# A change to a kernel

A Trainium2 kernel in raw Bass. Each change is traced through the code before it is run; then its result is given, and at the end why.

## The inputs

From the reference program:

~~~python
kernel_name = 'mk_adaln_d1_jaxref_r8_1b7f66'
_drawn_inputs = setup_inputs
def setup_inputs(seed: int=0):
    np.random.seed(seed)
    _w = jnp.asarray
    def _L0_attn_setup():
        import jax, jax.numpy as jnp
        import numpy as np
        B, T, C = (2, 256, 128)
        DIM, H = (128, 16)
        HD = DIM // H
        key = jax.random.key(seed)
        ks = jax.random.split(key, 6)
        s_in = 1.0 / np.sqrt(C)
        s_proj = 1.0 / np.sqrt(DIM)
        return {'x': jax.random.normal(ks[0], (B, T, C), dtype=jnp.float32), 'Wqkv': jax.random.normal(ks[1], (C, 3 * DIM), dtype=jnp.float32) * s_in, 'bqkv': jnp.zeros((3 * DIM,), dtype=jnp.float32), 'r_sigma': jnp.float32(0.1), 'Wproj': jax.random.normal(ks[2], (DIM, C), dtype=jnp.float32) * s_proj, 'bproj': jnp.zeros((C,), dtype=jnp.float32)}
    _L0_attn_in = _L0_attn_setup()
    def _L0_ffn_setup():
        import jax, jax.numpy as jnp
        import numpy as np
        B, T, D_IN, D_OUT = (4, 256, 128, 128)
        N_EXPERTS, N_ACTIVE = (8, 2)
        key = jax.random.key(seed)
        k1, k2, k3, k4, k5 = jax.random.split(key, 5)
        s_in = 1.0 / np.sqrt(D_IN)
        x = jax.random.normal(k1, (B, T, D_IN), dtype=jnp.float32)
        w_router = jax.random.uniform(k2, (N_EXPERTS, D_IN), jnp.float32, -s_in, s_in)
        b_router = jax.random.uniform(k3, (N_EXPERTS,), jnp.float32, -s_in, s_in)
        w_experts = jax.random.uniform(k4, (N_EXPERTS, D_OUT, D_IN), jnp.float32, -s_in, s_in)
        b_experts = jax.random.uniform(k5, (N_EXPERTS, D_OUT), jnp.float32, -s_in, s_in)
        return {'x': x, 'w_router': w_router, 'b_router': b_router, 'w_experts': w_experts, 'b_experts': b_experts}
    _L0_ffn_in = _L0_ffn_setup()
    _L0_c = _w((lambda *s: np.random.randn(*s).astype(np.float32) * 0.05)(16, 128))
    _L0_wmod = _w((lambda *s: np.random.randn(*s).astype(np.float32) * 0.05)(128, 6 * 128) * 128 ** (-0.5))
    _d = {'L0_attn_x': _L0_attn_in['x'], 'L0_attn_Wqkv': _L0_attn_in['Wqkv'], 'L0_attn_bqkv': _L0_attn_in['bqkv'], 'L0_attn_r_sigma': _L0_attn_in['r_sigma'], 'L0_attn_Wproj': _L0_attn_in['Wproj'], 'L0_attn_bproj': _L0_attn_in['bproj'], 'L0_ffn_w_router': _L0_ffn_in['w_router'], 'L0_ffn_b_router': _L0_ffn_in['b_router'], 'L0_ffn_w_experts': _L0_ffn_in['w_experts'], 'L0_ffn_b_experts': _L0_ffn_in['b_experts'], 'L0_c': _L0_c, 'L0_wmod': _L0_wmod}
    _x0 = _d['L0_attn_x']
    _d['L0_attn_x'] = jax.random.normal(jax.random.fold_in(jax.random.key(seed), 1), (16, 256, 128), dtype=_x0.dtype)
    del _x0
    return _d
def setup_inputs(seed=0):
    import zlib
    import numpy as np
    out = dict(_drawn_inputs(seed))
    spreads = {'L0_attn_bqkv': (0.0, 0.1), 'L0_attn_bproj': (0.0, 0.614)}
    factors = {'L0_ffn_b_experts': 8.0}
    for name, (base, spread) in spreads.items():
        noise = np.random.default_rng([zlib.crc32(name.encode()), seed]).standard_normal(out[name].shape)
        drawn = base * np.exp(spread * noise) if base else spread * noise
        out[name] = jnp.asarray(drawn.astype(out[name].dtype))
    for name, factor in factors.items():
        out[name] = (out[name] * factor).astype(out[name].dtype)
    return out
~~~

## The kernel

This version passes the check below. Parts that the changes do not touch are left out, as marked.

~~~python
from contextlib import ExitStack
import concourse.bass as bass
from concourse import mybir
F32 = mybir.dt.float32
F32R = mybir.dt.float32r
U32 = mybir.dt.uint32
ALU = mybir.AluOpType
ACT = mybir.ActivationFunctionType
AX = mybir.AxisListType
LN_EPS = 1e-5
GATE_MIN = 0.25
WARM = 20
LOOK = 5
def adaln_block(nc, x, w_qkv, b_qkv, sigma, w_proj, b_proj, w_router, b_router, w_experts, b_experts, cond, w_mod, out):
    NB, T, C = x.shape
    P = 128
    NT = T // P
    NE = w_router.shape[0]
    HD = 8
    H = C // HD
    R = 4
    G = H // R
    ROWS = P // R
    VBLK = 160
# ... lines 25 to 30 stand in the diff
    xv = x.rearrange("b (p t) c -> b p (t c)", t=NT)
    ov = out.rearrange("b (p t) c -> b p (t c)", t=NT)
    cb_dram = nc.dram_tensor("cb_rows", [NB, NQKV], F32).ap()
    rb_dram = nc.dram_tensor("rb_rows", [NB, RB], F32).ap()
    fb_dram = nc.dram_tensor("fb_rows", [NB, NE * C], F32).ap()
    with ExitStack() as ctx:
        def sb(name, shape, dt=F32):
            return ctx.enter_context(nc.sbuf_tensor(name, shape, dt))
        def sem(name):
            return ctx.enter_context(nc.semaphore(name))
        scores = ctx.enter_context(nc.psum_tensor("scores", [P, R, NT * T], F32))
        att_ps = ctx.enter_context(nc.psum_tensor("att_ps", [P, 512], F32))
        work = [ctx.enter_context(nc.psum_tensor(f"work{i}", [P, 512], F32)) for i in range(3)]
        x_all = sb("x_all", [P, NB, NT * C])
        cb_all = sb("cb_all", [P, NB, NQKV])
# ... lines 46 to 51 stand in the diff
        we_lo = sb("we_lo", [P, NW], F32R)
        wproj_sb = sb("wproj_sb", [P, C])
        scale_col = sb("scale_col", [P, 2, NB])
        sig = sb("sig", [P, 3])
# ... lines 56 to 62 left out
        xn = sb("xn", [P, 2, NT * C])
        h1_hi = sb("h1_hi", [P, T], F32R)
        h1_lo = sb("h1_lo", [P, T], F32R)
        qk = sb("qk", [P, 2, NT, C])
        sq = sb("sq", [P, 2, NT, C])
        norms = sb("norms", [P, 2, NT * H])
# ... lines 69 to 72 left out
        o_hi = sb("o_hi", [P, T], F32R)
        o_lo = sb("o_lo", [P, T], F32R)
        wg = sb("wg", [P, C])
        wg_hi = sb("wg_hi", [P, 2, C], F32R)
        wg_lo = sb("wg_lo", [P, 2, C], F32R)
        x2n = sb("x2n", [P, 2, NT * C])
        h2_hi = sb("h2_hi", [P, 2, T], F32R)
        h2_lo = sb("h2_lo", [P, 2, T], F32R)
        logit = sb("logit", [P, NT, NE])
# ... lines 82 to 84 left out
        mask = sb("mask", [P, 2, NT, 2, NE])
        mask_t = sb("mask_t", [2 * NE, T], F32R)
        fb_b = sb("fb_b", [2 * NE, C], F32R)
        acc = sb("acc", [P, 2, NT, C])
        gated = sb("gated", [P, NT * C])
# ... lines 90 to 112 left out
        ld_x0 = sem("ld_x0")
# ... lines 114 to 116 left out
        rows_in = sem("rows_in")
# ... lines 118 to 125 left out
        ld_cb0 = sem("ld_cb0")
        ld_fb = sem("ld_fb")
# ... lines 128 to 133 stand in the diff
        c_den = sem("c_den")
        c_rec = sem("c_rec")
# ... lines 136 to 142 left out
        cb_sb = sem("cb_sb")
        sig_ok = sem("sig_ok")
# ... lines 145 to 157 left out
        ln1_bn = sem("ln1_bn")
        ln1_mv = sem("ln1_mv")
        ln1_ve = sem("ln1_ve")
        ln1_rstd = sem("ln1_rstd")
        xn_ok = sem("xn_ok")
        t1_ps = sem("t1_ps")
        t1_hi = sem("t1_hi")
        t1_ok = sem("t1_ok")
        qkv_ps = sem("qkv_ps")
# ... lines 167 to 173 stand in the diff
        qk_a = sem("qk_a")
        qk_b = sem("qk_b")
        exp_a = sem("exp_a")
        exp_b = sem("exp_b")
# ... lines 178 to 184 stand in the diff
        proj_ps = sem("proj_ps")
        x1_ok = sem("x1_ok")
# ... lines 187 to 191 left out
        h2_ps = sem("h2_ps")
        h2_hi_ok = sem("h2_hi_ok")
        h2_ok = sem("h2_ok")
        r_ps = sem("r_ps")
        logit_ok = sem("logit_ok")
        top_ok = sem("top_ok")
        topi_ok = sem("topi_ok")
        eq_ok = sem("eq_ok")
        mask_ok = sem("mask_ok")
        m_ps = sem("m_ps")
        m_sb = sem("m_sb")
        fbb_ok = sem("fbb_ok")
        b_ps = sem("b_ps")
        acc_init = sem("acc_init")
        f_ps = sem("f_ps")
        acc_step = sem("acc_step")
        gated_ok = sem("gated_ok")
        res_ok = sem("res_ok")
        stk_q = stk[:, 0:NT * H * ROWS].rearrange("p (h w) -> p h w", w=ROWS)
        stk_k = stk[:, NT * H * ROWS:2 * NT * H * ROWS].rearrange("p (h w) -> p h w", w=ROWS)
        stk_qk = stk[:, :].rearrange("p (a n) -> p a n", a=2)
# ... lines 213 to 228 stand in the diff
            eng.wait_ge(semaphore, value)
        def col(t, b):
            return t[:, bass.ds(b, 1)]
        @block.sync
        def _(sp):
            sp.dma_start(c_sb[:, 0, :], cond).then_inc(ld_c, 16)
            sp.dma_start(w_mod_sb[:, :], w_mod).then_inc(ld_mod, 16)
            sp.dma_start(x_all[:, 0:2, :], xv[0:2].rearrange("b p n -> p b n")).then_inc(ld_x0, 16)
            sp.dma_start(sig[:, 0:1], sigma.partition_broadcast(P)).then_inc(ld_sig, 16)
# ... lines 238 to 241 left out
            sp.wait_ge(cb_sb, 1)
            sp.dma_start(cb_dram, cb16[:, :]).then_inc(st_cb, 16)
            sp.wait_ge(st_cb, 16)
            sp.dma_start(cb_all[:, 0:2, :], cb_dram[0:2].partition_broadcast(P)).then_inc(ld_cb0, 16)
# ... lines 246 to 254 left out
            sp.dma_start(rb_all[:, 0:LOOK, :], rb_dram[0:LOOK].partition_broadcast(P)).then_inc(rows_in, 16)
            sp.dma_start(cb_all[:, 2:LOOK, :], cb_dram[2:LOOK].partition_broadcast(P)).then_inc(rows_in, 16)
            def store(b):
# ... lines 258 to 269 stand in the diff
        @block.gpsimd
        def _(pool):
            nc.gpsimd.memset(ident[:, :], 0.0).then_inc(ident_z, 1)
            nc.gpsimd.memset(lo_rows[:, :], 0.0).then_inc(ident_z, 1)
            pool.wait_ge(ident_z, 2)
            nc.gpsimd.affine_select(out=ident[:, :], in_=ident[:, :], compare_op=ALU.not_equal, fill=1.0, base=0,
                                    pattern=[[-1, P]], channel_multiplier=1).then_inc(ident_ok, 1)
            nc.gpsimd.affine_select(out=lo_rows[:, :], in_=lo_rows[:, :], compare_op=ALU.is_ge, fill=-1.0, base=NE - 1,
                                    pattern=[[0, 1]], channel_multiplier=-1).then_inc(const_ok, 1)
            nc.gpsimd.memset(expo[:, :], -0.5).then_inc(expo_ok, 1)
            nc.gpsimd.memset(eps[:, :], LN_EPS).then_inc(expo_ok, 1)
            nc.gpsimd.memset(stk[:, :].bitcast(F32), 0.0).then_inc(const_ok, 1)
            nc.gpsimd.memset(vpad[:, :, :, :, :].rearrange("p a t r n -> p (a t r n)"), 0.0).then_inc(const_ok, 1)
            nc.gpsimd.iota(slot_e[:, :, :, :], [[0, NT], [0, 2], [1, NE]], base=0, channel_multiplier=0,
                           allow_small_or_imprecise_dtypes=True).then_inc(const_ok, 1)
            pool.wait_ge(const_ok, 4)
            nc.gpsimd.memset(stk_q[:, :, NQ + 2:NQ + 4].bitcast(F32), 1.0).then_inc(const_ok, 1)
            nc.gpsimd.memset(stk_k[:, :, NQ:NQ + 2].bitcast(F32), 1.0).then_inc(const_ok, 1)
            def rsqrt(n, b, bn, ve_ok, done):
                wait_apart(pool, bn, b + 1)
                nc.gpsimd.tensor_tensor(ve[:, n, :], mv[:, n, :, 1], eps[:, :], ALU.add).then_inc(ve_ok, 1)
# ... lines 291 to 336 stand in the diff
            act.dma_start(wqkv_sb[:, :], w_qkv).then_inc(ld_qkv, 16)
            act.dma_start(bq16[:, :], b_qkv.partition_broadcast(NB)).then_inc(ld_bq, 16)
            act.dma_start(bp16[:, :], b_proj.partition_broadcast(NB)).then_inc(ld_bp, 16)
            for r in range(R):
                act.dma_start(wproj_sb[r * ROWS:(r + 1) * ROWS, :],
                              w_proj.rearrange("(g r d) n -> r g d n", g=G, r=R)[r]).then_inc(ld_proj, 16)
            act.dma_start(x_all[:, 2:LOOK, :], xv[2:LOOK].rearrange("b p n -> p b n")).then_inc(rows_in, 16)
            act.wait_ge(ld_c, 16)
            nc.scalar.activation(c_sb[:, 1, :], c_sb[:, 0, :], ACT.Exp, scale=-1.0).then_inc(c_exp, 1)
            act.wait_ge(ld_qkv, 16)
            nc.scalar.copy(wq_hi[:, :], wqkv_sb[:, :]).then_inc(wq_hi_ok, 1)
            def expert_weights():
                act.wait_ge(wet_ps, 1)
                nc.scalar.copy(we_t[:, 0:2 * 512], scores[:, 0:2, :].rearrange("p r n -> p (r n)"))
                nc.scalar.copy(we_t[:, NE * C:NW], scores[:, 2, 0:NE]).then_inc(wet_sb, 1)
                act.wait_ge(wet_sb, 1)
                nc.scalar.copy(we_hi[:, :], we_t[:, :]).then_inc(we_hi_ok, 1)
            def exp(k, g, half):
# ... lines 355 to 357 left out
                if not isinstance(n, int) or n >= NP:
                    act.wait_ge(pv_done, n - NP + 1)
                nc.scalar.activation(probs[:, g, 2 * half:2 * half + 2, :], scores[:, 2 * half:2 * half + 2, :], ACT.Exp).then_inc(done, 1)
            def stack_out(b, q, g, bank):
                act.wait_ge(st_ps, 4 * b + g + 1)
# ... lines 363 to 402 stand in the diff
            v = nc.vector
            dve.wait_ge(c_exp, 1)
            v.tensor_scalar(c_sb[:, 1, :], c_sb[:, 1, :], 1.0, None, ALU.add).then_inc(c_den, 1)
            dve.wait_ge(c_den, 1)
            v.reciprocal(c_sb[:, 2, :], c_sb[:, 1, :]).then_inc(c_rec, 1)
            dve.wait_ge(c_rec, 1)
# ... lines 409 to 414 stand in the diff
            v.tensor_scalar(scale_col[:, :, :], mod_cols[:, 1:4:2, :], 1.0, None, ALU.add).then_inc(mod_sb, 1)
            dve.wait_ge(wq_hi_ok, 1)
            v.tensor_tensor(wq_lo[:, :], wqkv_sb[:, :], wq_hi[:, :].bitcast(F32), ALU.subtract).then_inc(wq_ok, 1)
            dve.wait_ge(ld_sig, 16)
            v.tensor_scalar(sig[:, 1:2], sig[:, 0:1], 2.0, None, ALU.mult).then_inc(sig_ok, 1)
            v.tensor_scalar(sig[:, 2:3], sig[:, 0:1], -1.0, None, ALU.mult).then_inc(sig_ok, 1)
            dve.wait_ge(cb_ps, 1)
            dve.wait_ge(ld_bq, 16)
            v.tensor_tensor(cb16[:, :], work[2][0:NB, 0:NQKV], bq16[:, :], ALU.add).then_inc(cb_sb, 1)
# ... lines 424 to 428 left out
            v.scalar_tensor_tensor(g_up[:, :, :], gates, 0.0, g_up[:, :, :], ALU.is_ge, ALU.mult).then_inc(g_step, 1)
            v.scalar_tensor_tensor(g_down[:, :, :], gates, 0.0, g_down[:, :, :], ALU.is_lt, ALU.mult).then_inc(g_step, 1)
# ... lines 431 to 433 left out
            v.tensor_tensor(rb16[:, 2 * C:3 * C], g_up[:, 1, :], g_down[:, 1, :], ALU.add).then_inc(gates_ok, 1)
            dve.wait_ge(g_step, 5)
            v.tensor_tensor(rb16[:, C:2 * C], rb16[:, 0:C], bp16[:, :], ALU.mult).then_inc(gates_ok, 1)
            def ln_stats(n, b, bn):
                for t in range(NT):
                    i = v.bn_stats(stats[:, n, t, :], x_all[:, b, t * C:(t + 1) * C])
                i.then_inc(bn, 1)
            def ln_aggregate(n, mv_ok):
                for t in range(NT):
                    i = v.bn_aggr(mv[:, n, t, :], stats[:, n, t, :])
                i.then_inc(mv_ok, 1)
            def normalise(n, dst, b, ready, done):
                dve.wait_ge(ready, b + 1)
                for t in range(NT):
                    i = v.tensor_scalar(dst[:, t * C:(t + 1) * C], x_all[:, b, t * C:(t + 1) * C], mv[:, n, t, 0:1],
                                        rstd[:, n, t:t + 1], ALU.subtract, ALU.mult)
                i.then_inc(done, 1)
# ... lines 451 to 471 stand in the diff
                for e in range(EC):
                    for t in range(NT):
                        j = NT * (EC * c + e) + t
                        if j < NT:
                            dve.wait_ge(acc_init, b + 1)
                        else:
                            dve.wait_ge(acc_step, NT * NE * b + j - NT + 1)
                        v.scalar_tensor_tensor(acc[:, q, t, :], work[bank][:, (t * EC + e) * C:(t * EC + e + 1) * C],
                                               mask[:, q, t, 0, EC * c + e:EC * c + e + 1], acc[:, q, t, :],
# ... lines 481 to 565 stand in the diff
                    dve.wait_ge(fb_h_ok, 1)
                    v.scalar_tensor_tensor(fb_all[:, :, :], fb_h[:, :, :].bitcast(F32), lo_rows[:, 0:1], fb_f32[:, :, :],
                                           ALU.mult, ALU.add).then_inc(fb_ok, 1)
                if isinstance(k, int) and k == -1:
                    dve.wait_ge(we_hi_ok, 1)
                    v.tensor_tensor(we_lo[:, :], we_t[:, :], we_hi[:, :].bitcast(F32), ALU.subtract).then_inc(we_ok, 1)
# ... lines 572 to 574 left out
                    for n, w in enumerate((512, 512, NE)):
                        i = v.tensor_tensor(fb16[:, 512 * n:512 * n + w], scores[0:NB, n, 0:w], be16[:, 512 * n:512 * n + w], ALU.add)
# ... lines 577 to 579 left out
                    v.tensor_copy(rb16[:, 3 * C:RB], fb16[:, NE * C:NW]).then_inc(rb_ok, 1)
            steps(dve, step)
        @block.tensor
        def _(pe):
# ... lines 584 to 597 left out
            def three(dst, a_hi, a_lo, b_hi, b_lo):
                pe.matmul(dst, a_hi, b_hi, start=True, stop=False)
                pe.matmul(dst, a_lo, b_hi, start=False, stop=False)
                return pe.matmul(dst, a_hi, b_lo, start=False, stop=True)
# ... lines 602 to 614 left out
            def qk_scores(k, par, g):
# ... lines 616 to 619 left out
                for half in range(2):
                    if not isinstance(n, int) or n > 0:
                        pe.wait_ge((exp_a, exp_b)[half], n)
                    for t in range(NT):
                        for r in (2 * half, 2 * half + 1):
                            rows = slice(r * ROWS, (r + 1) * ROWS)
                            i = pe.matmul(scores[:, r, t * T:(t + 1) * T], st_t[rows, par, g, t * P:(t + 1) * P],
                                          st_t[rows, par, g, T:2 * T], start=True, stop=True)
                    i.then_inc((qk_a, qk_b)[half], 1)
            def pv(b, q, g):
                pe.wait_ge(exp_a, 4 * b + g + 1)
                pe.wait_ge(exp_b, 4 * b + g + 1)
                if g == 0:
                    pe.wait_ge(qk_sb, NT * (b + 1))
                    if not isinstance(b, int) or b > 0:
                        pe.wait_ge(att_ok, b)
                for t in range(NT):
                    for r in range(R):
                        i = pe.matmul(att_ps[r * ROWS:(r + 1) * ROWS, 0:T], vpad[:, q, t, r, g * ROWS:(g + 1) * ROWS],
                                      probs[:, g, r, t * T:(t + 1) * T], start=(g == 0 and t == 0), stop=(g == G - 1 and t == NT - 1))
                i.then_inc(pv_done, 1)
# ... lines 641 to 648 stand in the diff
                    ts = slice(t * P, (t + 1) * P)
                    ws = slice(c * EC * C, (c + 1) * EC * C)
                    i = three(work[bank][:, t * EC * C:(t + 1) * EC * C], h2_hi[:, q, ts], h2_lo[:, q, ts], we_hi[:, ws], we_lo[:, ws])
# ... lines 652 to 687 stand in the diff
                    pv(k, par, 0)
                if has(k + 1):
# ... lines 690 to 734 stand in the diff
                    expert_weights()
# ... lines 736 to 750 stand in the diff
def kernel(**inputs):
# ... lines 752 to 768 left out
~~~

## The check

Each version is built for the chip and then run in the instruction-level simulator with its race detector on. The run must end, and the outputs must be finite and agree with the reference within bounds. A version can fail by a data race, a semaphore race, a deadlock, NaN or inf, wrong values, a read of memory that it has not written, or a refusal by the build. The simulator fills memory that was never written with NaN and refuses most reads of bytes that still belong to an earlier tile.

## Change 1, to the kernel above

~~~diff
--- before.py
+++ after.py
@@ -25,6 +25,7 @@
     NC = 4
     EC = NE // NC
     RB = 3 * C + NE
+    STEPS = NE * NT
     NP = 4
     NQKV = 3 * C
     NW = NE * C + NE
@@ -46,6 +47,7 @@
         rb_all = sb("rb_all", [P, NB, RB])
         fb_all = sb("fb_all", [2 * NE, NB, C], F32R)
         ident = sb("ident", [P, P])
+        ident_r = sb("ident_r", [P, P], F32R)
         wq_hi = sb("wq_hi", [P, NQKV], F32R)
         wq_lo = sb("wq_lo", [P, NQKV], F32R)
         we_hi = sb("we_hi", [P, NW], F32R)
@@ -128,6 +130,7 @@
         stored = sem("stored")
         ident_z = sem("ident_z")
         ident_ok = sem("ident_ok")
+        ident_r_ok = sem("ident_r_ok")
         const_ok = sem("const_ok")
         expo_ok = sem("expo_ok")
         c_exp = sem("c_exp")
@@ -167,7 +170,9 @@
         qk_sb = sem("qk_sb")
         sq_ok = sem("sq_ok")
         norm_ok = sem("norm_ok")
-        part_hi = sem("part_hi")
+        part_k = sem("part_k")
+        part_q = sem("part_q")
+        norm_hi = sem("norm_hi")
         stk_ok = sem("stk_ok")
         st_ps = sem("st_ps")
         st_sb = sem("st_sb")
@@ -178,7 +183,6 @@
         pv_done = sem("pv_done")
         att_hi = sem("att_hi")
         att_ok = sem("att_ok")
-        wg_f = sem("wg_f")
         wg_h = sem("wg_h")
         wg_ok = sem("wg_ok")
         xp_ok = sem("xp_ok")
@@ -213,16 +217,20 @@
         NQ = 3 * HD
         def norm_rows(i):
             return stk_qk[:, :, NQ + i:NQ + i + (NT * H - 1) * ROWS + 1:ROWS]
+        hi_rows_q = stk_q[:, :, 0:2 * HD].rearrange("p h (i d) -> p h i d", i=2)
+        hi_rows_k = stk_k[:, :, :].rearrange("p h (i d) -> p h i d", i=2)[:, :, :, 0:HD]
+        def twice(a):
+            return qk[:, a, :, :].rearrange("p t (h d) -> p (t h) d", d=HD).unsqueeze(2).broadcast_to([P, NT * H, 2, HD])
         block = ctx.enter_context(nc.Block())
         def has(b):
             return not isinstance(b, int) or 0 <= b < NB
         def steps(eng, step):
-            for k in range(-2, 2):
+            for k in range(-2, 4):
                 step(k, k % 2)
-            with eng.Fori(1, NB // 2 - 1, 1) as i:
+            with eng.Fori(2, NB // 2 - 1, 1) as i:
                 for u in range(2):
                     step(2 * i + u, u)
-            for k in range(NB - 2, NB + 2):
+            for k in range(NB - 2, NB + 3):
                 step(k, k % 2)
         def wait_apart(eng, semaphore, value):
             eng.wait_ge(ident_ok, 1)
@@ -258,12 +266,12 @@
                 sp.wait_ge(res_ok, b + 1)
                 sp.dma_start(ov[b], x_all[:, b, :]).then_inc(stored, 16)
             with sp.Fori(0, NB - LOOK, 1) as b:
-                store(b)
                 sp.wait_ge(rows_in, 48 * b + 48)
                 n = b + LOOK
                 sp.dma_start(x_all[:, n, :], xv[n]).then_inc(rows_in, 16)
                 sp.dma_start(cb_all[:, n, :], cb_dram[n].partition_broadcast(P)).then_inc(rows_in, 16)
                 sp.dma_start(rb_all[:, n, :], rb_dram[n].partition_broadcast(P)).then_inc(rows_in, 16)
+                store(b)
             with sp.Fori(NB - LOOK, NB, 1) as b:
                 store(b)
             sp.wait_ge(stored, 16 * NB)
@@ -291,46 +299,46 @@
                 wait_apart(pool, ve_ok, b + 1)
                 nc.gpsimd.tensor_tensor(rstd[:, n, :], ve[:, n, :], expo[:, :], ALU.pow).then_inc(done, 1)
             def step(k, par):
+                odd = (par + 1) % 2
+                if has(k + 2):
+                    rsqrt(0, k + 2, ln1_mv, ln1_ve, ln1_rstd)
+                if has(k - 3):
+                    b = k - 3
+                    wait_apart(pool, acc_step, STEPS * (b + 1))
+                    for t in range(NT):
+                        i = nc.gpsimd.tensor_tensor(gated[:, t * C:(t + 1) * C], acc[:, odd, t, :], rb_all[:, b, 2 * C:3 * C], ALU.mult)
+                    i.then_inc(gated_ok, 1)
+                    wait_apart(pool, gated_ok, b + 1)
+                    nc.gpsimd.tensor_tensor(x_all[:, b, :], x_all[:, b, :], gated[:, :], ALU.add).then_inc(res_ok, 1)
                 if has(k - 2):
                     b = k - 2
-                    if not isinstance(k, int) or k > 2:
+                    if has(k - 3):
                         wait_apart(pool, b_ps, b)
                     else:
                         pool.wait_ge(fb_ok, 1)
                     nc.gpsimd.tensor_copy(fb_b[:, :], fb_all[:, b, :].bitcast(F32)).then_inc(fbb_ok, 1)
                 if has(k - 1):
-                    b, q = k - 1, (par + 1) % 2
-                    if isinstance(k, int) and k == 1:
+                    b = k - 1
+                    if has(k - 2):
+                        wait_apart(pool, wg_ok, b)
+                    else:
                         pool.wait_ge(rows_in, 48)
                         pool.wait_ge(ld_proj, 16 * R)
-                    if not isinstance(k, int) or k > 1:
-                        wait_apart(pool, wg_ok, b)
-                    nc.gpsimd.tensor_tensor(wg[:, :], wproj_sb[:, :], rb_all[:, b, 0:C], ALU.mult).then_inc(wg_f, 1)
-                    wait_apart(pool, wg_f, b + 1)
-                    nc.gpsimd.tensor_copy(wg_hi[:, q, :], wg[:, :]).then_inc(wg_h, 1)
+                    nc.gpsimd.tensor_tensor(wg[:, :], wproj_sb[:, :], rb_all[:, b, 0:C], ALU.mult)
+                    nc.gpsimd.tensor_tensor(wg_hi[:, odd, :], wproj_sb[:, :], rb_all[:, b, 0:C], ALU.mult).then_inc(wg_h, 1)
                     wait_apart(pool, wg_h, b + 1)
-                    nc.gpsimd.tensor_tensor(wg_lo[:, q, :], wg[:, :], wg_hi[:, q, :].bitcast(F32), ALU.subtract).then_inc(wg_ok, 1)
+                    nc.gpsimd.tensor_tensor(wg_lo[:, odd, :], wg[:, :], wg_hi[:, odd, :].bitcast(F32), ALU.subtract).then_inc(wg_ok, 1)
                     for t in range(NT):
                         xs = x_all[:, b, t * C:(t + 1) * C]
                         i = nc.gpsimd.tensor_tensor(xs, xs, rb_all[:, b, C:2 * C], ALU.add)
                     i.then_inc(xp_ok, 1)
                 if has(k + 1):
                     b = k + 1
-                    pool.wait_ge(qk_sb, 2 * b + 2)
-                    nc.gpsimd.tensor_tensor(sq[:, :, :, :].rearrange("p a t c -> p (a t c)"), qk[:, :, :, :].rearrange("p a t c -> p (a t c)"),
-                                            qk[:, :, :, :].rearrange("p a t c -> p (a t c)"), ALU.mult).then_inc(sq_ok, 1)
-                if has(k + 2):
-                    rsqrt(0, k + 2, ln1_mv, ln1_ve, ln1_rstd)
+                    pool.wait_ge(qk_sb, NT * (b + 1))
+                    flat = qk[:, :, :, :].rearrange("p a t c -> p (a t c)")
+                    nc.gpsimd.tensor_tensor(sq[:, :, :, :].rearrange("p a t c -> p (a t c)"), flat, flat, ALU.mult).then_inc(sq_ok, 1)
                 if has(k - 1):
                     rsqrt(1, k - 1, ln2_mv, ln2_ve, ln2_rstd)
-                if has(k - 2):
-                    b, q = k - 2, par
-                    wait_apart(pool, acc_step, NE * NT * (b + 1))
-                    for t in range(NT):
-                        i = nc.gpsimd.tensor_tensor(gated[:, t * C:(t + 1) * C], acc[:, q, t, :], rb_all[:, b, 2 * C:3 * C], ALU.mult)
-                    i.then_inc(gated_ok, 1)
-                    wait_apart(pool, gated_ok, b + 1)
-                    nc.gpsimd.tensor_tensor(x_all[:, b, :], x_all[:, b, :], gated[:, :], ALU.add).then_inc(res_ok, 1)
             steps(pool, step)
         @block.scalar
         def _(act):
@@ -363,40 +371,52 @@
                 nc.scalar.copy(st_t[:, q, g, :], work[bank][:, :]).then_inc(st_sb, 1)
             def step(k, par):
                 odd = (par + 1) % 2
+                a, b, c = range(3)
                 if has(k):
                     exp(k, 0, 0)
-                    stack_out(k, par, 2, 0)
                     exp(k, 0, 1)
-                    stack_out(k, par, 3, 1)
-                if has(k - 2):
-                    act.wait_ge(h2_ps, k - 1)
-                    nc.scalar.activation(h2_hi[:, par, :], work[2][:, 0:T], ACT.Identity, scale=col(scale_col[:, 1, :], k - 2)).then_inc(h2_hi_ok, 1)
+                    stack_out(k, par, 2, b)
+                    stack_out(k, par, 3, c)
                 if has(k - 1):
                     act.wait_ge(pv_done, 4 * k)
                     nc.scalar.copy(o_hi[:, :], att_ps[:, 0:T]).then_inc(att_hi, 1)
+                if has(k - 2):
+                    act.wait_ge(h2_ps, k - 1)
+                    nc.scalar.activation(h2_hi[:, par, :], work[b][:, 0:T], ACT.Identity, scale=col(scale_col[:, 1, :], k - 2)).then_inc(h2_hi_ok, 1)
                 if has(k + 1):
                     act.wait_ge(t1_ps, k + 2)
-                    nc.scalar.activation(h1_hi[:, :], work[0][:, 0:T], ACT.Identity, scale=col(scale_col[:, 0, :], k + 1)).then_inc(t1_hi, 1)
+                    nc.scalar.activation(h1_hi[:, :], work[c][:, 0:T], ACT.Identity, scale=col(scale_col[:, 0, :], k + 1)).then_inc(t1_hi, 1)
                 if has(k):
                     exp(k, 1, 0)
                     exp(k, 1, 1)
+                if has(k - 2):
+                    act.wait_ge(m_ps, k - 1)
+                    nc.scalar.copy(mask_t[:, :], work[a][0:2 * NE, T:2 * T]).then_inc(m_sb, 1)
+                if has(k):
                     exp(k, 2, 0)
-                if has(k - 2):
-                    act.wait_ge(m_ps, k - 1)
-                    nc.scalar.copy(mask_t[:, :], work[1][0:2 * NE, T:2 * T]).then_inc(m_sb, 1)
+                if has(k + 1):
+                    n = k + 1
+                    if has(k):
+                        act.wait_ge(st_ps, 4 * n)
+                    elif isinstance(k, int) and k == -1:
+                        act.wait_ge(sig_ok, 2)
+                        act.wait_ge(const_ok, 6)
+                    act.wait_ge(qk_sb, NT * (n + 1))
+                    nc.scalar.copy(hi_rows_k, twice(1)).then_inc(part_k, 1)
+                    nc.scalar.activation(hi_rows_q, twice(0), ACT.Identity, scale=sig[:, 1:2]).then_inc(part_q, 1)
                 if has(k):
                     exp(k, 2, 1)
                 if has(k - 2):
                     act.wait_ge(b_ps, k - 1)
-                    nc.scalar.copy(acc[:, par, :, :].rearrange("p t c -> p (t c)"), work[2][:, 0:NT * C]).then_inc(acc_init, 1)
+                    nc.scalar.copy(acc[:, par, :, :].rearrange("p t c -> p (t c)"), work[a][:, 0:NT * C]).then_inc(acc_init, 1)
                 if has(k):
                     exp(k, 3, 0)
                     exp(k, 3, 1)
                 if isinstance(k, int) and k == -1:
                     expert_weights()
                 if has(k + 1):
-                    stack_out(k + 1, odd, 0, 0)
-                    stack_out(k + 1, odd, 1, 1)
+                    stack_out(k + 1, odd, 0, c)
+                    stack_out(k + 1, odd, 1, a)
             steps(act, step)
         @block.vector
         def _(dve):
@@ -409,6 +429,7 @@
             v.tensor_tensor(c_sb[:, 1, :], c_sb[:, 0, :], c_sb[:, 2, :], ALU.mult).then_inc(c_silu, 1)
             dve.wait_ge(ct_ps, 1)
             v.tensor_copy(s_t[:, :], work[0][:, 0:NB]).then_inc(ct_sb, 1)
+            v.tensor_copy(ident_r[:, :], ident[:, :]).then_inc(ident_r_ok, 1)
             dve.wait_ge(mod_ps, 1)
             mod_cols = work[1][:, 0:4 * NB].rearrange("p (m b) -> p m b", m=4)
             v.tensor_copy(shift_col[:, :, :], mod_cols[:, 0:4:2, :]).then_inc(mod_sb, 1)
@@ -451,21 +472,13 @@
             def split_qk(b):
                 q2 = qk[:, 0, :, :].rearrange("p t (h d) -> p (t h) d", d=HD)
                 k2 = qk[:, 1, :, :].rearrange("p t (h d) -> p (t h) d", d=HD)
-                if not isinstance(b, int) or b > 0:
-                    dve.wait_ge(st_ps, 4 * b)
-                dve.wait_ge(qk_sb, NT * (b + 1))
-                for i in range(2):
-                    v.tensor_scalar(stk_q[:, :, i * HD:(i + 1) * HD], q2, sig[:, 1:2], None, ALU.mult)
-                    j = v.tensor_copy(stk_k[:, :, 2 * i * HD:(2 * i + 1) * HD], k2)
-                j.then_inc(part_hi, 1)
-                dve.wait_ge(sq_ok, b + 1)
-                v.tensor_reduce(norms[:, :, :], sq[:, :, :, :].rearrange("p a t (h d) -> p (a t h) d", d=HD), AX.X, ALU.add).then_inc(norm_ok, 1)
-                dve.wait_ge(part_hi, 2 * b + 1)
+                dve.wait_ge(norm_ok, b + 1)
+                v.tensor_scalar(norm_rows(0), norms[:, :, :], sig[:, 2:3], None, ALU.mult).then_inc(norm_hi, 1)
+                dve.wait_ge(part_k, b + 1)
+                v.tensor_tensor(stk_k[:, :, HD:2 * HD], k2, stk_k[:, :, 0:HD].bitcast(F32), ALU.subtract)
+                dve.wait_ge(part_q, b + 1)
                 v.scalar_tensor_tensor(stk_q[:, :, 2 * HD:3 * HD], q2, sig[:, 1:2], stk_q[:, :, 0:HD].bitcast(F32), ALU.mult, ALU.subtract)
-                v.tensor_tensor(stk_k[:, :, HD:2 * HD], k2, stk_k[:, :, 0:HD].bitcast(F32), ALU.subtract)
-                dve.wait_ge(norm_ok, b + 1)
-                v.tensor_scalar(norm_rows(0), norms[:, :, :], sig[:, 2:3], None, ALU.mult).then_inc(part_hi, 1)
-                dve.wait_ge(part_hi, 2 * b + 2)
+                dve.wait_ge(norm_hi, b + 1)
                 v.scalar_tensor_tensor(norm_rows(1), norms[:, :, :], sig[:, 2:3], norm_rows(0).bitcast(F32), ALU.mult, ALU.subtract).then_inc(stk_ok, 1)
             def experts(b, q, c, bank):
                 dve.wait_ge(f_ps, NC * b + c + 1)
@@ -481,85 +494,88 @@
                                                ALU.mult, ALU.add).then_inc(acc_step, 1)
             def step(k, par):
                 odd = (par + 1) % 2
-                if has(k - 2):
-                    dve.wait_ge(h2_hi_ok, k - 1)
-                    v.scalar_tensor_tensor(h2_lo[:, par, :], work[2][:, 0:T], col(scale_col[:, 1, :], k - 2), h2_hi[:, par, :].bitcast(F32),
-                                           ALU.mult, ALU.subtract).then_inc(h2_ok, 1)
+                a, b, c = range(3)
+                if has(k + 2):
+                    if isinstance(k, int) and k <= 0:
+                        dve.wait_ge(*((ld_x0, 16), (ld_x0, 16), (rows_in, 48))[k + 2])
+                    elif not isinstance(k, int) or k != 1:
+                        wait_apart(dve, rows_in, 48 * k - 48)
+                    ln_stats(0, k + 2, ln1_bn)
+                    dve.wait_ge(ln1_bn, k + 3)
+                if has(k - 3):
+                    experts(k - 3, odd, 3, a)
+                if has(k + 2):
+                    ln_aggregate(0, ln1_mv)
                 if has(k - 1):
                     dve.wait_ge(att_hi, k)
                     v.tensor_tensor(o_lo[:, :], att_ps[:, 0:T], o_hi[:, :].bitcast(F32), ALU.subtract).then_inc(att_ok, 1)
+                if has(k - 2):
+                    dve.wait_ge(h2_hi_ok, k - 1)
+                    v.scalar_tensor_tensor(h2_lo[:, par, :], work[b][:, 0:T], col(scale_col[:, 1, :], k - 2), h2_hi[:, par, :].bitcast(F32),
+                                           ALU.mult, ALU.subtract).then_inc(h2_ok, 1)
                 if has(k + 1):
                     dve.wait_ge(t1_hi, k + 2)
-                    v.scalar_tensor_tensor(h1_lo[:, :], work[0][:, 0:T], col(scale_col[:, 0, :], k + 1), h1_hi[:, :].bitcast(F32),
+                    v.scalar_tensor_tensor(h1_lo[:, :], work[c][:, 0:T], col(scale_col[:, 0, :], k + 1), h1_hi[:, :].bitcast(F32),
                                            ALU.mult, ALU.subtract).then_inc(t1_ok, 1)
                 if has(k - 2):
-                    b = k - 2
-                    dve.wait_ge(r_ps, b + 1)
-                    for t in range(NT):
-                        i = v.tensor_tensor(logit[:, t, :], work[1][:, t * NE:(t + 1) * NE], rb_all[:, b, 3 * C:RB], ALU.add)
+                    n = k - 2
+                    dve.wait_ge(r_ps, n + 1)
+                    for t in range(NT):
+                        i = v.tensor_tensor(logit[:, t, :], work[a][:, t * NE:(t + 1) * NE], rb_all[:, n, 3 * C:RB], ALU.add)
                     i.then_inc(logit_ok, 1)
-                    wait_apart(dve, logit_ok, b + 1)
+                    wait_apart(dve, logit_ok, n + 1)
                     for t in range(NT):
                         i = v.max(top[:, t, :], logit[:, t, :])
                     i.then_inc(top_ok, 1)
-                    wait_apart(dve, top_ok, b + 1)
+                    wait_apart(dve, top_ok, n + 1)
                     for t in range(NT):
                         i = v.max_index(topi[:, t, :], top[:, t, :], logit[:, t, :])
                     i.then_inc(topi_ok, 1)
-                    dve.wait_ge(topi_ok, b + 1)
+                    dve.wait_ge(topi_ok, n + 1)
                     v.tensor_tensor(eq[:, :, :, :], slot_e[:, :, :, :], topi[:, :, 0:2].unsqueeze(3).broadcast_to([P, NT, 2, NE]),
                                     ALU.is_equal).then_inc(eq_ok, 1)
-                    dve.wait_ge(eq_ok, b + 1)
+                    dve.wait_ge(eq_ok, n + 1)
                     v.tensor_tensor(mask[:, par, :, :, :], eq[:, :, 0:1, :].broadcast_to([P, NT, 2, NE]),
                                     eq[:, :, 1:2, :].broadcast_to([P, NT, 2, NE]), ALU.add).then_inc(mask_ok, 1)
                 if has(k + 1):
-                    b = k + 1
-                    if isinstance(k, int) and k <= 1:
-                        if k == -1:
-                            dve.wait_ge(ld_cb0, 16)
-                            dve.wait_ge(const_ok, 6)
-                    for t in range(NT):
-                        bank = work[(2, 0)[t]]
-                        dve.wait_ge(qkv_ps, NT * b + t + 1)
+                    n = k + 1
+                    if isinstance(k, int) and k == -1:
+                        dve.wait_ge(ld_cb0, 16)
+                        dve.wait_ge(const_ok, 6)
+                    for t in range(NT):
+                        bank = work[(b, c)[t]]
+                        dve.wait_ge(qkv_ps, NT * n + t + 1)
                         v.tensor_tensor(qk[:, :, t, :], bank[:, 0:2 * C].rearrange("p (a c) -> p a c", a=2),
-                                        cb_all[:, b, 0:2 * C].rearrange("p (a c) -> p a c", a=2), ALU.add)
+                                        cb_all[:, n, 0:2 * C].rearrange("p (a c) -> p a c", a=2), ALU.add)
                         v.tensor_tensor(vpad[:, odd, t, :, :].rearrange("p r (g w) -> p r g w", g=G)[:, :, :, 0:HD],
                                         bank[:, 2 * C:3 * C].rearrange("p (g r d) -> p r g d", r=R, g=G),
-                                        cb_all[:, b, 2 * C:3 * C].rearrange("p (g r d) -> p r g d", r=R, g=G), ALU.add).then_inc(qk_sb, 1)
-                if has(k - 2):
-                    experts(k - 2, par, 0, 1)
-                if has(k - 1):
-                    b = k - 1
-                    dve.wait_ge(proj_ps, b + 1)
-                    dve.wait_ge(xp_ok, b + 1)
-                    v.tensor_tensor(x_all[:, b, :], work[0][:, 0:NT * C], x_all[:, b, :], ALU.add).then_inc(x1_ok, 1)
-                if has(k + 1):
-                    split_qk(k + 1)
+                                        cb_all[:, n, 2 * C:3 * C].rearrange("p (g r d) -> p r g d", r=R, g=G), ALU.add).then_inc(qk_sb, 1)
+                if has(k + 2):
+                    normalise(0, xn[:, par, :], k + 2, ln1_rstd, xn_ok)
+                if has(k - 1):
+                    n = k - 1
+                    dve.wait_ge(proj_ps, n + 1)
+                    dve.wait_ge(xp_ok, n + 1)
+                    v.tensor_tensor(x_all[:, n, :], work[b][:, 0:NT * C], x_all[:, n, :], ALU.add).then_inc(x1_ok, 1)
+                if has(k - 2):
+                    experts(k - 2, par, 0, c)
+                if has(k + 1):
+                    dve.wait_ge(sq_ok, k + 2)
+                    v.tensor_reduce(norms[:, :, :], sq[:, :, :, :].rearrange("p a t (h d) -> p (a t h) d", d=HD), AX.X, ALU.add).then_inc(norm_ok, 1)
                 if has(k - 1):
                     wait_apart(dve, x1_ok, k)
                     ln_stats(1, k - 1, ln2_bn)
                     dve.wait_ge(ln2_bn, k)
-                if has(k - 2):
-                    experts(k - 2, par, 1, 1)
+                if has(k + 1):
+                    split_qk(k + 1)
+                if has(k - 2):
+                    experts(k - 2, par, 1, a)
                 if has(k - 1):
                     ln_aggregate(1, ln2_mv)
-                if has(k + 2):
-                    if isinstance(k, int) and k <= 0:
-                        dve.wait_ge(*((ld_x0, 16), (ld_x0, 16), (rows_in, 48))[k + 2])
-                    elif not isinstance(k, int):
-                        dve.wait_ge(rows_in, 48 * k - 48)
-                    ln_stats(0, k + 2, ln1_bn)
-                    dve.wait_ge(ln1_bn, k + 3)
-                if has(k - 2):
-                    experts(k - 2, par, 2, 2)
-                if has(k + 2):
-                    ln_aggregate(0, ln1_mv)
+                if has(k - 2):
+                    experts(k - 2, par, 2, b)
                 if has(k - 1):
                     normalise(1, x2n[:, odd, :], k - 1, ln2_rstd, x2n_ok)
-                if has(k + 2):
-                    normalise(0, xn[:, par, :], k + 2, ln1_rstd, xn_ok)
-                if has(k - 2):
-                    experts(k - 2, par, 3, 2)
                 if isinstance(k, int) and k == 0:
                     dve.wait_ge(ld_fb, 32)
                     v.tensor_copy(fb_h[:, :, :], fb_f32[:, :, :]).then_inc(fb_h_ok, 1)
@@ -641,8 +657,8 @@
             def stack(b, g, bank):
                 for a, src in enumerate((stk_q, stk_k)):
                     for t in range(NT):
-                        heads = src[:, t * H + g * R:t * H + (g + 1) * R, :].bitcast(F32).rearrange("p r w -> p (r w)")
-                        i = pe.transpose(work[bank][:, a * T + t * P:a * T + (t + 1) * P], heads, ident[:, :])
+                        heads = src[:, t * H + g * R:t * H + (g + 1) * R, :].rearrange("p r w -> p (r w)")
+                        i = pe.transpose(work[bank][:, a * T + t * P:a * T + (t + 1) * P].bitcast(F32R), heads, ident_r[:, :])
                 i.then_inc(st_ps, 1)
             def expert_chunk(b, q, c, bank):
                 for t in range(NT):
@@ -652,36 +668,53 @@
                 i.then_inc(f_ps, 1)
             def step(k, par):
                 odd = (par + 1) % 2
+                a, b, c = range(3)
                 if has(k):
                     qk_scores(k, par, 0)
+                if has(k - 3):
+                    if has(k):
+                        pe.wait_ge(st_sb, 4 * k + 2)
+                    else:
+                        pe.wait_ge(acc_step, STEPS * (k - 3) + 2 * STEPS // NC)
+                    expert_chunk(k - 3, odd, 3, a)
+                if has(k):
+                    if has(k - 3):
+                        pe.wait_ge(acc_step, STEPS * (k - 3) + 3 * STEPS // NC)
+                    elif isinstance(k, int) and k == 2:
+                        pe.wait_ge(x1_ok, 1)
+                    stack(k, 2, b)
                     pe.wait_ge(st_sb, 4 * k + 1)
-                    stack(k, 2, 0)
-                    pe.wait_ge(st_sb, 4 * k + 2)
-                    stack(k, 3, 1)
+                    stack(k, 3, c)
+                if has(k - 1):
+                    pv(k - 1, odd, 3)
                 if has(k - 2):
                     pe.wait_ge(x2n_ok, k - 1)
-                    if not isinstance(k, int) or k > 2:
-                        pe.wait_ge(acc_step, NT * NE * (k - 2))
-                    for t in range(NT):
-                        i = pe.transpose(work[2][:, t * P:(t + 1) * P], x2n[:, par, t * C:(t + 1) * C], ident[:, :])
+                    if has(k):
+                        pe.wait_ge(st_sb, 4 * k + 3)
+                    else:
+                        pe.wait_ge(acc_step, STEPS * (k - 3) + 3 * STEPS // NC)
+                    for t in range(NT):
+                        i = pe.transpose(work[b][:, t * P:(t + 1) * P], x2n[:, par, t * C:(t + 1) * C], ident[:, :])
                     i.then_inc(h2_ps, 1)
-                if has(k - 1):
-                    pv(k - 1, odd, 3)
                 if has(k + 1):
                     pe.wait_ge(xn_ok, k + 2)
                     if has(k):
-                        pe.wait_ge(st_sb, 4 * k + 3)
-                    for t in range(NT):
-                        i = pe.transpose(work[0][:, t * P:(t + 1) * P], xn[:, odd, t * C:(t + 1) * C], ident[:, :])
+                        pe.wait_ge(st_sb, 4 * k + 4)
+                    elif isinstance(k, int) and k == -1:
+                        pe.wait_ge(cb_sb, 1)
+                    for t in range(NT):
+                        i = pe.transpose(work[c][:, t * P:(t + 1) * P], xn[:, odd, t * C:(t + 1) * C], ident[:, :])
                     i.then_inc(t1_ps, 1)
                 if has(k):
                     qk_scores(k, par, 1)
                 if has(k - 2):
                     pe.wait_ge(h2_ok, k - 1)
-                    if isinstance(k, int) and k == 2:
+                    if has(k - 3):
+                        pe.wait_ge(acc_step, STEPS * (k - 2))
+                    else:
                         pe.wait_ge(we_ok, 1)
                     for t in range(NT):
-                        i = three(work[1][:, t * NE:(t + 1) * NE], h2_hi[:, par, t * P:(t + 1) * P], h2_lo[:, par, t * P:(t + 1) * P],
+                        i = three(work[a][:, t * NE:(t + 1) * NE], h2_hi[:, par, t * P:(t + 1) * P], h2_lo[:, par, t * P:(t + 1) * P],
                                   we_hi[:, NE * C:NW], we_lo[:, NE * C:NW])
                     i.then_inc(r_ps, 1)
                 if has(k):
@@ -690,45 +723,48 @@
                     pe.wait_ge(t1_ok, k + 2)
                     if isinstance(k, int) and k == -1:
                         pe.wait_ge(wq_ok, 1)
-                        pe.wait_ge(cb_sb, 1)
-                    for t in range(NT):
-                        i = three(work[(2, 0)[t]][:, 0:NQKV], h1_hi[:, t * P:(t + 1) * P], h1_lo[:, t * P:(t + 1) * P], wq_hi[:, :], wq_lo[:, :])
+                        pe.wait_ge(ident_r_ok, 1)
+                    for t in range(NT):
+                        i = three(work[(b, c)[t]][:, 0:NQKV], h1_hi[:, t * P:(t + 1) * P], h1_lo[:, t * P:(t + 1) * P], wq_hi[:, :], wq_lo[:, :])
                         i.then_inc(qkv_ps, 1)
                 if has(k - 2):
                     pe.wait_ge(mask_ok, k - 1)
                     for t in range(NT):
-                        i = pe.transpose(work[1][0:2 * NE, T + t * P:T + (t + 1) * P], mask[:, par, t, :, :].rearrange("p a e -> p (a e)"), ident[:, :])
+                        i = pe.transpose(work[a][0:2 * NE, T + t * P:T + (t + 1) * P], mask[:, par, t, :, :].rearrange("p a e -> p (a e)"), ident[:, :])
                     i.then_inc(m_ps, 1)
                 if has(k):
                     qk_scores(k, par, 2)
-                if has(k - 2):
-                    pe.wait_ge(m_sb, k - 1)
-                    expert_chunk(k - 2, par, 0, 1)
-                    pe.wait_ge(fbb_ok, k - 1)
-                    if has(k + 1):
-                        pe.wait_ge(qk_sb, NT * (k + 1) + 1)
-                    for t in range(NT):
-                        i = pe.matmul(work[2][:, t * C:(t + 1) * C], mask_t[:, t * P:(t + 1) * P], fb_b[:, :], start=True, stop=True)
-                    i.then_inc(b_ps, 1)
-                if has(k):
-                    pv(k, par, 1)
                 if has(k - 1):
                     pe.wait_ge(att_ok, k)
                     pe.wait_ge(wg_ok, k)
                     if has(k + 1):
-                        pe.wait_ge(qk_sb, NT * (k + 2))
-                    for t in range(NT):
-                        i = three(work[0][:, t * C:(t + 1) * C], o_hi[:, t * P:(t + 1) * P], o_lo[:, t * P:(t + 1) * P],
+                        pe.wait_ge(qk_sb, NT * (k + 1) + 1)
+                    for t in range(NT):
+                        i = three(work[b][:, t * C:(t + 1) * C], o_hi[:, t * P:(t + 1) * P], o_lo[:, t * P:(t + 1) * P],
                                   wg_hi[:, odd, :], wg_lo[:, odd, :])
                     i.then_inc(proj_ps, 1)
                 if has(k - 2):
-                    pe.wait_ge(acc_step, NT * NE * (k - 2) + NT * EC)
-                    expert_chunk(k - 2, par, 1, 1)
+                    if has(k + 1):
+                        pe.wait_ge(qk_sb, NT * (k + 2))
+                    elif has(k):
+                        pe.wait_ge(st_sb, 4 * k + 4)
+                    expert_chunk(k - 2, par, 0, c)
+                    pe.wait_ge(m_sb, k - 1)
+                    pe.wait_ge(fbb_ok, k - 1)
+                    for t in range(NT):
+                        i = pe.matmul(work[a][:, t * C:(t + 1) * C], mask_t[:, t * P:(t + 1) * P], fb_b[:, :], start=True, stop=True)
+                    i.then_inc(b_ps, 1)
+                if has(k):
+                    pv(k, par, 1)
+                if has(k - 2):
+                    pe.wait_ge(acc_init, k - 1)
+                    expert_chunk(k - 2, par, 1, a)
                 if has(k):
                     qk_scores(k, par, 3)
                 if has(k - 2):
-                    pe.wait_ge(acc_init, k - 1)
-                    expert_chunk(k - 2, par, 2, 2)
+                    if has(k - 1):
+                        pe.wait_ge(x1_ok, k)
+                    expert_chunk(k - 2, par, 2, b)
                 if has(k):
                     pv(k, par, 2)
                 if isinstance(k, int) and k == -1:
@@ -736,15 +772,12 @@
                     warm_up(WARM)
                 if has(k + 1):
                     pe.wait_ge(stk_ok, k + 2)
-                    if has(k - 1):
-                        pe.wait_ge(x1_ok, k)
-                    stack(k + 1, 0, 0)
                     if has(k - 2):
-                        pe.wait_ge(acc_step, NT * NE * (k - 2) + 2 * NT * EC)
-                    stack(k + 1, 1, 1)
-                if has(k - 2):
-                    pe.wait_ge(acc_step, NT * NE * (k - 2) + 3 * NT * EC)
-                    expert_chunk(k - 2, par, 3, 2)
+                        pe.wait_ge(acc_step, STEPS * (k - 2) + STEPS // NC)
+                    stack(k + 1, 0, c)
+                    if has(k - 2):
+                        pe.wait_ge(acc_step, STEPS * (k - 2) + 2 * STEPS // NC)
+                    stack(k + 1, 1, a)
             steps(pe, step)
 _INS = ['L0_attn_x', 'L0_attn_Wqkv', 'L0_attn_bqkv', 'L0_attn_r_sigma', 'L0_attn_Wproj', 'L0_attn_bproj',
         'L0_ffn_w_router', 'L0_ffn_b_router', 'L0_ffn_w_experts', 'L0_ffn_b_experts', 'L0_c', 'L0_wmod']
~~~

### Trace

Step 1, hunks in order.
- `STEPS = NE * NT` = 16. `ident_r` (F32R, 512 B per partition) and `ident_r_ok` are new. `part_hi` splits into `part_k`, `part_q`, `norm_hi`; `wg_f` goes.
- Views `hi_rows_q`, `hi_rows_k`, `twice`. `steps` now runs k=-2..3, a loop k=4..13, then k=14..18.
- SP: `store(b)` moves behind the three loads.
- Pool: ln1 rsqrt and the residual come first, the latter for block k-3; `wg_hi` is computed as its own product.
- ACT: hi parts of q and k move here; banks are named a=0, b=1, c=2.
- DVE: `ident_r` copy, shorter `split_qk`, expert chunk 3 moved to the next step, new order.
- PE: stack transposes in F32R; t1 in c, h2 in b, router, mask and bias in a, proj in b, chunks 0..3 in c, a, b, a; new waits.

Step 2, trip counts. `Fori(2, NB // 2 - 1)` gives i=2..6, so k=4..13. There k-3≥1 and k+2≤15, so every `has` being true is right. k=18 handles block 15's chunk 3 and residual. Every block gets chunks 0 to 2 at k=b+2 and chunk 3 at k=b+3, with parity `odd`, which is (b) mod 2. Counts end at 256 for `acc_step`.

Step 3, SP. Can DVE starve? DVE step k needs 48k-48, supplied by SP trip b=k-3 (48+48(k-2)). That trip follows `store(k-4)`, needing `res_ok` k-3, produced in Pool step k-1 from DVE chunk 3 of step k-1. That precedes DVE step k. k=2 needs 48, k=3 needs 96, issued after only the initial 48. Each wait value is the full sum issued so far, since SP waits for 48b+48 before adding more, so no partial DMA count can satisfy it. `x_all` has NB slots, so early loads overwrite nothing.

Step 4, bank a. Step k on PE:
- chunk 3 of k-3 waits `st_sb, 4 * k + 2`, the copy of stack(k,1,a). For k=16..18 it waits for 16(k-3)+8, the readout of chunk 1, the last user of a.
- router waits `acc_step, STEPS * (k - 2)`, all of chunk 3 read.
- mask transpose waits `mask_ok`, after the logits were read.
- bias waits `m_sb`; chunk 1 waits `acc_init`; stack 1 waits 16(k-2)+8.
At k=-1 the first user is stack 1, after the setup read of `work[0]`. Bank a is clean.

Step 5, bank b. stack(k,2) waits 16(k-3)+12, chunk 2 of k-3; at k=2 `x1_ok` 1 covers proj(0); at k=0 and 1 the earlier qkv tile was read before `stk_ok`. h2 waits `st_sb` 4k+3, or 16(k-3)+12 in the tail. qkv t=0 follows `h2_ok`. proj waits `qk_sb` 2(k+1)+1. chunk 2 waits `x1_ok` k; at k=17 the last user is h2, closed by `h2_ok`. The setup value `mod_cols` in `work[1]`: its DVE reads precede the normalise behind `xn_ok`, awaited before the first t1.

Step 6, bank c. stack(k,3) follows `st_sb` 4k+1; t1 waits 4k+4, or `cb_sb` 1 at k=-1, which protects the cb16 result in `work[2]`. qkv t=1 waits `t1_ok`. chunk 0 waits `qk_sb` 2(k+2), at k=15 `st_sb` 64, at k=16 and 17 the earlier awaited 16(k-3)+8 covers chunk 0. stack 0 waits 16(k-2)+4. The PSUM page's bank collision rule is respected: each reader finishes before PE writes.

Step 7, is the lost `dve.wait_ge(st_ps, 4 * b)` a hazard for `norm_rows(0)`? DVE writes it after `norm_ok`, from `sq_ok`, from `qk_sb`, from `qkv_ps` of block k+1. PE issued that after the t1 that waited `st_sb` 4k+4, and ACT took that after `st_ps` 4k+4. The old rows have been read. ACT's own hi writes wait `st_ps, 4 * n`, the same count.

Step 8, shapes of the ACT writes. `hi_rows_q` covers columns 0:8 and 8:16; `hi_rows_k` covers 0:8 and 16:24. Those are the old slices. Both sides are [P,32,2,8]. At k=-1 `sig_ok` 2 and `const_ok` 6 guard scale and memsets. DVE reads the hi parts after `part_k` and `part_q`, so PE's `stk_ok` inherits them. `qk` is next overwritten after DVE passed `part_q` and `sq_ok`.

Step 9, F32R transposes. `ident_r` is written after `ct_ps`; the identity's readiness there rests on an unseen PE transpose. PE waits `ident_r_ok` before the first stack. Input, identity and output view are all F32R. The values of `stk` were stored as F32R, or are exact 0 and 1 set through `bitcast(F32)`, so nothing is lost. Whether the builder objects to a memset of F32 bytes feeding an F32R operand the Trainium skill does not say; this is a residual doubt.

Step 10, Pool. `wg` carries no increment, but `wg_h` sits on the following instruction; `gated` is used in this manner too. `wg_hi[odd]` was last read by proj(k-3) in step k-2, before the `acc_step` awaited here. `wg` is overwritten after `wg_ok`. `wg_hi` is the same product rounded, so `wg_lo` is its remainder. At k=1 the else branch waits rows and projection weights; at k=2 `fb_ok`.

Step 11, acc and mask. ACT fills `acc[par]` after `b_ps`, which needs `fbb_ok` of Pool step k, after Pool read that buffer for block k-4 in step k-1. `mask[par]` was last read by chunk 3 of k-4 on DVE in step k-1. `h2_hi[par]` was last read by that chunk on PE, before `h2_ps` k-1.

Step 12, cycles. DVE's `x1` needs proj (needs qk t=0, `wg_ok`) and `xp_ok`; Pool reaches both after chunk 3 of k-3. DVE's xn normalise needs `ln1_rstd`, Pool's first action. Chunk 0's readout needs `acc_init`; ACT reaches it after `qk_sb` and exp(2,1), and PE issued bias and qk 2 by then. chunk 1 precedes qk 3, while `acc_init` precedes exp 3. ACT's `part_k` needs only DVE work placed before chunk 0. PE's router needs chunk 3 read, early in DVE's step. No cycle shows.

Step 13, space and semaphores. Growth is 512 B and two semaphores net; the total cannot be formed from printed lines.

Step 14, weighing. No printed access lacks an order. The riskiest new access is the DVE write of `norm_rows(0)` without the old wait, closed by `pe.wait_ge(st_sb, 4 * k + 4)` ahead of t1. The doubt left is a build rule for F32R transposes. The forecast is a pass.

Verdict before the run: it passes the check (chance of passing: 84 in 100).

### Result

The version passed the check.

## Why change 1 passed

A near version deadlocked:

~~~text
DeadlockException: Deadlock detected!
simulate(): machine quiescent with 9 timeline(s) still parked — deadlock:
  Core 0: DVE waits for SP, SP waits for PL, PL waits for DVE.
  The program has branches, so an instruction said to be still to come may never run.
  Core 0: DVE is stuck at I-1249 (BNStats, kernel.py:460): rows_in (Sem107) is 48 and must be >= 96. SP I-110 (DMACopy, kernel.py:272) would add 16, but comes 4 instructions after I-3574, where SP is stuck; 2 more instructions would add to it.
[cut]
~~~

From that version to this one:

~~~diff
--- before.py
+++ after.py
@@ -267,5 +267,4 @@
                 sp.dma_start(ov[b], x_all[:, b, :]).then_inc(stored, 16)
             with sp.Fori(0, NB - LOOK, 1) as b:
-                store(b)
                 sp.wait_ge(rows_in, 48 * b + 48)
                 n = b + LOOK
@@ -273,4 +272,5 @@
                 sp.dma_start(cb_all[:, n, :], cb_dram[n].partition_broadcast(P)).then_inc(rows_in, 16)
                 sp.dma_start(rb_all[:, n, :], rb_dram[n].partition_broadcast(P)).then_inc(rows_in, 16)
+                store(b)
             with sp.Fori(NB - LOOK, NB, 1) as b:
                 store(b)
~~~

The place most easily broken is the ring between SP, Pool and DVE. Change 1 moves expert chunk 3 and the residual of block k-3 into step k, and DVE now begins step k with `wait_apart(dve, rows_in, 48 * k - 48)`. Only after that wait does it reach `experts(k - 3, odd, 3, a)`, which Pool awaits before raising `res_ok`.

The near version keeps `store(b)` ahead of the three loads. At k=3 DVE needs 96. SP trip 0 would bring 48 to 96, but first waits `res_ok` 1. Pool raises that after `acc_step` 16, whose last increments come from chunk 3 of block 0, behind DVE's wait. The message says the same: `rows_in` is 48, must be >= 96, and DVE waits for SP, SP for PL, PL for DVE. That k=3 is the stuck step follows from the code.

With `store(b)` last, trip 0 loads block 5 with no store before it. Trip k-3 follows only `store(k-4)`, whose `res_ok` k-3 comes from DVE and Pool step k-1, so the ring is open. The early load harms nothing, because `x_all` has NB slots.

The kernel before the change could store first because its residual for block k-3 ran in Pool step k-1. The rule, that every increment must be reachable without the wait it serves, comes from the code; the message confirms it.

The trace in hindsight. The forecast was right. Step 3 decided it: it asked whether DVE can starve and traced trip k-3 back to `store(k-4)`, `res_ok` k-3 and step k-1. Recounted, 48+48(k-2) equals 48k-48, giving 48 at k=2 and 96 at k=3. It did not work out what the old store order would have done.



Step 9 rested on an unseen PE transpose for the identity's readiness and left open whether the builder accepts F32R transposes fed by memsets through `bitcast(F32)`; the pass settles that for this build. Step 13 could form no space total; the build found room. The pass also bears out the absence of a cycle in step 12 for the simulator. Nothing ran on a chip.

To carry over. When a change delays the work that releases a store by one pipeline step, check whether loads queued behind that store feed a wait that now comes before that work on the same engine, and count the first trip where the prefetch runs out.
